# A change to a kernel

A Trainium2 kernel in raw Bass. Each change is traced through the code before it is run; then its result is given, and at the end why.

## The inputs

From the reference program:

~~~python
kernel_name = 'mk_gnn_preln_d2_gnn_r64_96c50f'
~~~

The reference program's inputs, by name, type and shape:

~~~text
x: float32 [50000, 128]
src: int32 [12500]
dst: int32 [12500]
edge_attr_128: float32 [12500, 128]
edge_weight1: float32 [12500, 1]
L0_gnn_W_in: float32 [128, 128]
L0_gnn_b_in: float32 [128]
L0_gnn_Wq: float32 [2, 128, 128]
L0_gnn_bq: float32 [2, 128]
L0_gnn_Wk: float32 [2, 128, 128]
L0_gnn_bk: float32 [2, 128]
L0_gnn_Wv: float32 [2, 128, 128]
L0_gnn_bv: float32 [2, 128]
L0_gnn_We: float32 [2, 1, 128]
L0_gnn_Wskip: float32 [2, 128, 128]
L0_gnn_bskip: float32 [2, 128]
L0_gnn_Wbeta: float32 [2, 384, 1]
L0_gnn_bn_gamma: float32 [2, 128]
L0_gnn_bn_beta: float32 [2, 128]
L1_gnn_u: float32 [64, 128]
L1_gnn_W1a: float32 [256, 256]
L1_gnn_b1a: float32 [256]
L1_gnn_W1b: float32 [256, 128]
L1_gnn_b1b: float32 [128]
L1_gnn_W2a: float32 [384, 256]
L1_gnn_b2a: float32 [256]
L1_gnn_W2b: float32 [256, 128]
L1_gnn_b2b: float32 [128]
~~~

## The kernel

This version passes the check below. Parts that the changes do not touch are left out, as marked.

~~~python
from collections import namedtuple
from contextlib import ExitStack, contextmanager
import concourse.bass as bass
from concourse import mybir
ALU = mybir.AluOpType
# ... lines 6 to 11 stand in the diff
CH = TILE * TILES
NCHUNK, ECHUNK = NODES // CH, EDGES // CH
SPLIT = 112
EPS = 1e-5
BIG = 1.0e37
MAPW = 16
NOWHERE = 1 << 20
AHEAD_CHUNKS = 4
AHEAD = 20
MAP0 = 12
def Group(**named):
    return namedtuple("Group", named)(**named)
def made(k):
    return k + AHEAD + 1
def pipeline(eng, n, unroll, stages, peel=0):
    head = max(lag for lag, _ in stages) + peel
    turns = (n - head) // unroll
    def peeled(t):
        for lag, stage in stages:
            if 0 <= t - lag < n:
                stage(t - lag, (t - lag) % unroll, (t - lag) // unroll)
    for t in range(head):
        peeled(t)
    with eng.Fori(0, turns) as i:
        for s in range(unroll):
            for lag, stage in stages:
                d = head + s - lag
                stage(unroll * i + d, d % unroll, i + d // unroll)
    for t in range(head + unroll * turns, n + head - peel):
        peeled(t)
def unrolled(n, ring, stages):
    for t in range(n + max(lag for lag, _ in stages)):
        for lag, stage in stages:
            if 0 <= t - lag < n:
                stage(t - lag, (t - lag) % ring, (t - lag) // ring)
@contextmanager
def phase(nc, name, also=()):
    sems, begin = [], []
    def sem(n, at=0):
        sems.append(nc.alloc_semaphore(f"{name}_{n}"))
        if at:
            begin.append((sems[-1], at))
        return sems[-1]
    def start(eng):
        for s, at in begin:
            eng.sem_inc(s, at)
    with ExitStack() as ctx:
        yield Group(
# ... lines 60 to 62 left out
            count=lambda n: sem(n),
# ... lines 64 to 97 left out
def norm_aggr(dve, st, mv, stats_seen, aggr_made):
    dve.sem_inc(stats_seen, 1)
    for j in range(st.shape[1]):
        last = dve.bn_aggr(mv[:, j], st[:, j])
    last.then_inc(aggr_made, 1)
def pair_stats(dve, x, st, sem):
    for t in range(0, x.shape[1], 2):
        last = dve.bn_stats(st[:, t:t + 2].rearrange("p t s -> p (t s)"), x[:, t:t + 2].rearrange("p t f -> p f t"))
    last.then_inc(sem, 1)
def norm_bias(dve, nb, mv, rstd, sem):
    dve.scalar_tensor_tensor(out=nb, in0=mv[:, :, 0], scalar=-1.0, in1=rstd, op0=ALU.mult, op1=ALU.mult).then_inc(sem, 1)
def norm_relu(act, xn, x, rstd, nb, sem):
    for j in range(x.shape[1]):
        last = act.activation(xn[:, j], x[:, j], ACT.Relu, bias=nb[:, j:j + 1], scale=rstd[:, j:j + 1])
    last.then_inc(sem, 1)
def to_T(pe, ps, rows, ident, sem):
    for j in range(TILES):
        last = pe.transpose(ps[:, j * TILE:(j + 1) * TILE], rows[:, j], ident[0:TILE, 0:TILE])
    last.then_inc(sem, 1)
def to_rows(pe, ps, t, ident, ordered, sem):
    for j in range(TILES):
        last = pe.transpose(ps[0:TILE, j * D:(j + 1) * D], tile_cols(t, j, ordered), ident[:])
    last.then_inc(sem, 1)
def first_layer_in(nc, a, w, scratch, early, edge):
    U, X, DST, SRC, HALF = 6, 18, 4, 5, TILES // 2
    chunks = NCHUNK + 2 * ECHUNK
    rounds = chunks // U
    with phase(nc, "first", (early.written, early.flagged)) as ph:
        index = ph.sb("index", [TILE, 2, 2, TILES], I32)
        x = ph.sb("x", [TILE, X, TILES, D])
        xn = ph.sb("xn", [TILE, 2, TILES, D])
        st = ph.sb("st", [TILE, 2, U * TILES, 3])
        rstd, nb = (ph.sb(n, [TILE, 2, U * TILES]) for n in ("rstd", "nb"))
        ve, half_bits, guess_bits = ph.sb("ve", [TILE, U * TILES]), ph.sb("half_bits", [TILE, U * TILES], I32), ph.sb("guess_bits", [TILE, U * TILES], I32)
        root, part = ph.sb("root", [TILE, 2, U * TILES]), ph.sb("part", [TILE, 2, U * TILES])
        h0, sig = ph.sb("h0", [128, 2, CH]), ph.sb("sig", [128, 2, CH])
        h1, y = ph.sb("h1", [128, DST, CH]), ph.sb("y", [128, SRC, CH])
        cont, ywn = ph.sb("cont", [128, 2, CH]), ph.sb("ywn", [128, CH])
        beta3, wskipT, gate_x, gate_cols = (ph.sb(n, [128, LAYERS, f]) for n, f in (("beta3", 3), ("wskipT", D), ("gate_x", D), ("gate_cols", 2)))
        ucol, b2a, w2u, ones = (ph.sb(n, [128, f]) for n, f in (("ucol", 1), ("b2a", 2), ("w2u", 256), ("ones", D)))
# ... lines 138 to 143 stand in the diff
        LOADED, LATER, GATE_STEPS = 16 * 9, 16 * 20, 4 * LAYERS + 5
        psT, psW, psX, psZ = ([ph.ps(f"{n}{s}") for s in range(2)] for n in ("psT", "psW", "psX", "psZ"))
        small, gate = psX[1], psZ[1]
        x_loaded = ph.loaded("x_loaded", X)
        index_loaded, flags_loaded = [ph.loaded(f"index_loaded{e}_", 2) for e in range(2)], ph.loaded("flags_loaded", 2)
        xd_stored = ph.stored("xd_stored", 2)
        h1_stored, y_stored = ph.stored("h1_stored", DST), ph.stored("y_stored", SRC)
        names = "stats rstd nb xn xn2 xT h0 w_in h1 xz sig y ystats ywn"
        m = Group(**{n: ph.stage(n + "_made") for n in names.split()})
        root_step = ph.count("root_step")
        x_full = lambda k: 32 if k % U < DST else 16 * TILES
        def chunk(k):
            q, r = k % U, k // U
            return (4 * r + q) * CH if q < DST else r * CH
        def h1_of(k):
            q, r = k % U, k // U
            return h1[:, q] if q < DST else (edge.hd if q == DST else edge.hs)[:, r]
        def kept(k, back=0):
            k -= back
            return made(5 * (k // U) + min(k % U, DST))
        with nc.Block() as block:
            @block.sync
            def _(sp):
                ph.start(sp)
                def load(k):
                    if k % U < DST:
                        hold(sp, ph.seen, m.xn, made(k - X))
                        hold(sp, ph.seen, m.xn2, made(k - X))
                        move_rows(sp, flat(x, k % X), rows_of(a["x"], chunk(k)), x_loaded[k % X])
                def load_index(k):
                    r, end = k // U, k % U - DST
                    if end < 0:
                        return
                    if r >= 2:
                        before = k - 2 * U
                        hold(sp, ph.seen, x_loaded[before % X], x_full(k) * (before // X + 1))
                    sp.dma_start(index[:, end, r % 2], index_slot(a["src" if end else "dst"], r * CH)).then_inc(index_loaded[end][r % 2], 16)
                def store_x(k):
                    if k % U == DST:
                        r = k // U
                        hold(sp, ph.seen, x_loaded[k % X], x_full(k) * (k // X + 1))
                        move_rows(sp, rows_of(scratch.xd, r * CH), flat(x, k % X), xd_stored[r % 2])
                def load_flags(k):
                    if k % U == DST:
                        r = k // U
                        if r == 0:
                            sp.wait_ge(early.flagged, 32)
                        hold(sp, ph.seen, m.ywn, made(r - 2))
                        sp.dma_start(cont[:, r % 2], run_row(scratch.ct, chunk(k) + 1)).then_inc(flags_loaded[r % 2], 16)
                def store_h(k):
                    q = k % U
                    if q < DST:
                        hold(sp, ph.seen, m.h1, made(k))
                        sp.dma_start(cols_of(scratch.hT, chunk(k)), h1[:, q]).then_inc(h1_stored[q], 16)
                def store_y(k):
                    q = k % U
                    if q != SRC:
                        hold(sp, ph.seen, m.y, kept(k))
                        sp.dma_start(cols_of(scratch.yT if q < DST else scratch.ywT, chunk(k)), y[:, q]).then_inc(y_stored[q], 16)
                def load_weights(k):
                    if k != DST:
                        return
                    sp.dma_start(w.W_in[:], a["L0_gnn_W_in"]).then_inc(loaded, 16)
                    for l in range(LAYERS):
                        sp.dma_start(w.Wskip[:, l], a["L0_gnn_Wskip"][l]).then_inc(loaded, 16)
                    sp.dma_start(w2u[:], a["L1_gnn_W2a"][256:384]).then_inc(loaded, 16)
                    for l in range(LAYERS):
                        sp.dma_start(w.Wq[:, l], a["L0_gnn_Wq"][l]).then_inc(later_loaded, 16)
                        sp.dma_start(w.Wk[:, l], a["L0_gnn_Wk"][l]).then_inc(later_loaded, 16)
                        sp.dma_start(w.Wv[:, l], a["L0_gnn_Wv"][l]).then_inc(later_loaded, 16)
                    for t, name in ((w.W1a, "W1a"), (w.W1b, "W1b"), (w.W2b, "W2b")):
                        sp.dma_start(t[:], a["L1_gnn_" + name].rearrange("(b k) m -> k b m", k=128)).then_inc(later_loaded, 16)
                    sp.dma_start(w.W2a[:], a["L1_gnn_W2a"][0:256].rearrange("(b k) m -> k b m", k=128)).then_inc(later_loaded, 16)
                def store_tables(k):
                    if k == 2 * U:
                        sp.wait_ge(flags_made, 1)
# ... lines 220 to 232 stand in the diff
                    for stored in sems:
                        sp.wait_ge(stored, 16 + 16 * rounds)
            @block.gpsimd
            def _(pool):
                last_node = pool.to_reg(NODES - 1)
                pool.memset(win[:], -1).then_inc(win_made, 1)
                pool.memset(ones[:], 1.0).then_inc(ones_made, 1)
                pool.memset(w.ident[:], 0.0).then_inc(ones_made, 1)
                pool.memset(w.heads[:], 0.0).then_inc(ones_made, 1)
                pool.memset(w.blocks[:], 0.0).then_inc(ones_made, 1)
                pool.memset(w.power[:], -0.5).then_inc(ones_made, 1)
                pool.memset(w.eps[:], EPS).then_inc(ones_made, 1)
                pool.memset(w.two[:], 2.0).then_inc(ones_made, 1)
                pool.wait_ge(ones_made, 7)
                pool.affine_select(out=w.ident[:], in_=w.ident[:], compare_op=ALU.not_equal, fill=1.0, base=0,
                                   pattern=[[-1, 128]], channel_multiplier=1).then_inc(ones_made, 1)
                def number_nodes(k):
                    if k == 3 * U:
                        pool.iota(ident_map[:], [[1, NODES // TILE], [0, MAPW]], base=0, channel_multiplier=NODES // TILE).then_inc(map_made, 1)
                def fetch(k):
                    r, q = k // U, k % U
                    if q < 2:
                        return
                    end, half = (q - 2) // 2, q % 2
                    to = r * U + DST + end
                    pool.wait_ge(index_loaded[end][r % 2], 16 * (r // 2) + 16)
                    pool.wait_ge(m.xn, made(to - X))
                    pool.wait_ge(m.xn2, made(to - X))
                    if end == 0:
                        pool.wait_ge(xd_stored[r % 2], 32 * (r // 2) + 16)
                    pool.sem_inc(ph.seen, 1)
                    for j in (2 * half, 2 * half + 1):
                        pool.indirect_dma_start(x[:, to % X, j], None, a["x"], bass.IndirectOffsetOnAxis(index[:, end, r % 2, j:j + 1], 0),
                                                bounds_check=last_node, oob_is_err=False).then_inc(x_loaded[to % X], 16)
                steps(chunks, [(0, fetch), (0, number_nodes)])
            @block.vector
            def _(dve):
                n = 0
                def after(ins):
                    nonlocal n
                    n += 1
                    ins.then_inc(root_step, 1)
                    dve.wait_ge(root_step, n)
                def stats(k):
                    q, r = k % U, k // U
                    dve.wait_ge(x_loaded[k % X], x_full(k) * (k // X + 1))
                    dve.wait_ge(m.nb, made(r - 2))
                    pair_stats(dve, x[:, k % X], st[:, r % 2, q * TILES:(q + 1) * TILES], m.stats)
                def make_gates(k):
                    if k != DST - 1:
                        return
                    g = 0
                    def next_gate(ins):
                        nonlocal g
                        g += 1
                        ins.then_inc(gate_step, 1)
                        dve.wait_ge(gate_step, g)
                    dve.wait_ge(loaded, LOADED)
                    dve.wait_ge(ones_made, 8)
                    for l in range(LAYERS):
                        next_gate(dve.tensor_tensor(gate_cols[:, l, 0:1], beta3[:, l, 0:1], beta3[:, l, 2:3], ALU.add))
                        next_gate(dve.tensor_tensor(gate_cols[:, l, 1:2], beta3[:, l, 1:2], beta3[:, l, 2:3], ALU.subtract))
                        next_gate(dve.tensor_scalar(w.gate_out[:, l], ones[:], gate_cols[:, l, 0:1], None, ALU.mult))
                        next_gate(dve.tensor_scalar(gate_x[:, l], ones[:], gate_cols[:, l, 1:2], None, ALU.mult))
                    next_gate(dve.tensor_scalar(w.minus[:], w.ident[:], -1.0, None, ALU.mult))
                    dve.wait_ge(products_made, 1)
                    next_gate(dve.tensor_copy(wskipT[:].rearrange("p l f -> p (l f)"), small[:, 0:LAYERS * D]))
                    for h in range(HEADS):
                        dve.memset(w.heads[h * HD:(h + 1) * HD, h * HD + 31:h * HD + 32], float(HD) ** -0.5)
# ... lines 302 to 307 stand in the diff
                    next_gate(dve.tensor_tensor(w.b2u[:], gate[:, 300:302], b2a[:], ALU.add))
                def make_ends(k):
                    if k == 3 * U:
                        after(dve.tensor_tensor(apart[:], win[:, 1:CH + 1], win[:, 2:CH + 2], ALU.not_equal))
                    elif k == 3 * U + 1:
                        after(dve.scalar_tensor_tensor(out=lifted[:], in0=win[:, 1:CH + 1], scalar=float(-NOWHERE), in1=apart[:], op0=ALU.add, op1=ALU.mult))
                    elif k == 3 * U + 2:
                        dve.tensor_scalar(endi[:], lifted[:], float(NOWHERE), None, ALU.add).then_inc(ends_made, 1)
                def guess_root(k):
                    if k % U != U - 1:
                        return
                    dve.wait_ge(m.stats, made(k))
                    after(dve.tensor_scalar(ve[:], st[:, k // U % 2, :, 2], 1.0 / D, EPS, ALU.mult, ALU.add))
                    after(dve.tensor_scalar(half_bits[:], ve[:].bitcast(I32), 1, None, ALU.logical_shift_right))
                    after(dve.tensor_scalar(guess_bits[:], half_bits[:], -1.0, float(0x5f3759df), ALU.mult, ALU.add))
                def newton(i):
                    def step(k):
                        if k % U != U - 1:
                            return
                        s = k // U % 2
                        guess = root[:, i - 1] if i else guess_bits[:].bitcast(F32)
                        after(dve.tensor_tensor(part[:, 0], ve[:], guess, ALU.mult))
                        after(dve.scalar_tensor_tensor(out=part[:, 1], in0=part[:, 0], scalar=-0.5, in1=guess, op0=ALU.mult, op1=ALU.mult))
                        if i == 2:
                            dve.wait_ge(m.xn, made(k - 2 * U))
                            dve.wait_ge(m.xn2, made(k - 2 * U))
                        after(dve.scalar_tensor_tensor(out=rstd[:, s] if i == 2 else root[:, i], in0=part[:, 1], scalar=1.5, in1=guess,
                                                       op0=ALU.add, op1=ALU.mult))
                        if i == 2:
                            dve.scalar_tensor_tensor(out=nb[:, s], in0=st[:, s, :, 1], scalar=-1.0, in1=rstd[:, s],
                                                     op0=ALU.mult, op1=ALU.mult).then_inc(m.nb, 1)
                    return step
                def make_xn(k):
                    q, s = k % U, k // U % 2
                    dve.wait_ge(m.nb, made(k // U))
                    dve.wait_ge(m.xT, made(k - 2))
                    for j in range(HALF):
                        i = q * TILES + j
                        last = dve.tensor_scalar(xn[:, k % 2, j], x[:, k % X, j], rstd[:, s, i:i + 1], nb[:, s, i:i + 1], ALU.mult, ALU.add)
                    last.then_inc(m.xn2, 1)
# ... lines 348 to 406 left out
            def _(act):
                with nc.allow_non_contiguous_dma(reason="one word a partition"):
# ... lines 409 to 415 left out
                    act.dma_start(win[1:ECHUNK - 1], bass.AP(d.tensor, d.offset + CH - 1, [[CH, ECHUNK - 2], [1, CH + 2]])).then_inc(dst_loaded, 16)
                    act.dma_start(win[0:1, 1:CH + 2], d[0:CH + 1].rearrange("(o e) -> o e", o=1)).then_inc(dst_loaded, 16)
                    act.dma_start(win[ECHUNK - 1:ECHUNK, 0:CH + 1], d[EDGES - CH - 1:EDGES].rearrange("(o e) -> o e", o=1)).then_inc(dst_loaded, 16)
# ... lines 419 to 440 left out
                def make_h1(k):
# ... lines 442 to 446 left out
                    elif k // U == MAP0:
                        act.wait_ge(early.written, 48)
# ... lines 449 to 456 left out
def batch_norm_space(ph):
    return Group(agg=ph.sb("bn_agg", [128, 3, 2]), sq=ph.sb("bn_sq", [128, 3]), tmp=ph.sb("bn_tmp", [128, 8]), rs=ph.sb("bn_rs", [128, 4]),
                 step=ph.count("bn_step"), powered=ph.count("bn_powered"))
BN_STEPS, BN_BEFORE_POWER = 16, 12
def batch_norm_scale(dve, w, l, b):
    n = 0
    ratio = EDGES / NODES
    agg, sq, tmp, rs = b.agg, b.sq, b.tmp, b.rs
    def after(ins):
        nonlocal n
        n += 1
        ins.then_inc(b.step, 1)
        dve.wait_ge(b.step, n)
    after(dve.bn_aggr(agg[:, 0], w.ystats[:]))
    after(dve.bn_aggr(agg[:, 1], w.wends[:]))
    after(dve.bn_aggr(agg[:, 2], w.ends[:]))
    after(dve.tensor_tensor(sq[:], agg[:, :, 0], agg[:, :, 0], ALU.mult))
    after(dve.tensor_tensor(sq[:], sq[:], agg[:, :, 1], ALU.add))
    after(dve.tensor_tensor(tmp[:, 0:1], agg[:, 1, 0:1], agg[:, 2, 0:1], ALU.subtract))
    after(dve.scalar_tensor_tensor(out=tmp[:, 1:2], in0=tmp[:, 0:1], scalar=ratio, in1=agg[:, 0, 0:1], op0=ALU.mult, op1=ALU.add))
    after(dve.tensor_tensor(tmp[:, 2:3], sq[:, 2:3], sq[:, 1:2], ALU.subtract))
    after(dve.scalar_tensor_tensor(out=tmp[:, 3:4], in0=tmp[:, 2:3], scalar=ratio, in1=sq[:, 0:1], op0=ALU.mult, op1=ALU.add))
    after(dve.tensor_tensor(tmp[:, 4:5], tmp[:, 1:2], tmp[:, 1:2], ALU.mult))
    after(dve.tensor_tensor(tmp[:, 5:6], tmp[:, 3:4], tmp[:, 4:5], ALU.subtract))
    after(dve.tensor_scalar(rs[:, 0:1], tmp[:, 5:6], 0.0, EPS, ALU.max, ALU.add))
    dve.wait_ge(b.powered, 1)
    after(dve.tensor_tensor(w.bn[:, 0:1], w.gamma[:, l:l + 1], rs[:, 1:2], ALU.mult))
    after(dve.tensor_scalar(w.bn_neg[:], w.bn[:, 0:1], -1.0, None, ALU.mult))
    after(dve.tensor_tensor(tmp[:, 6:7], tmp[:, 1:2], w.bn[:, 0:1], ALU.mult))
    after(dve.tensor_tensor(w.bn[:, 1:2], w.beta[:, l:l + 1], tmp[:, 6:7], ALU.subtract))
def batch_norm_power(pool, w, b):
    pool.wait_ge(b.step, BN_BEFORE_POWER)
    pool.tensor_tensor(b.rs[:, 1:2], b.rs[:, 0:1], w.power[:, 0:1], ALU.pow).then_inc(b.powered, 1)
def dense_second(nc, a, w, scratch, edge):
    U = 8
    with phase(nc, "second") as ph:
        yin = ph.sb("yin", [128, U, CH])
        hin = ph.sb("hin", [128, U, CH])
        h2 = ph.sb("h2", [128, 4, CH])
        rows = ph.sb("rows", [TILE, 6, TILES, D])
        y = ph.sb("y", [128, 8, CH])
        psR, psE, psXe, psZe = ph.ps("psR"), ph.ps("psE"), ph.ps("psXe"), ph.ps("psZe")
        psX = [ph.ps(f"psX{s}") for s in range(2)]
        psZ = [ph.ps(f"psZ{s}") for s in range(2)]
        y_loaded, h_loaded = ph.loaded("y_loaded", U // 2), ph.loaded("h_loaded", U // 2)
        rows_stored, rows_stored2 = (ph.stored(n, 3) for n in ("rows_stored", "rows_stored2"))
        y_stored = ph.stored("y_stored", 4)
        src, src_row = ph.sb("src", [TILE, NCHUNK], I32), w.src_row.rearrange("p c j -> p (c j)")
# ... lines 505 to 511 stand in the diff
        e_loaded, erows_stored = ph.loaded("e_loaded", 2), ph.stored("erows_stored", 2)
        e = Group(**{n: ph.stage(f"edge_{n}_made") for n in "yb bn bnw hn hw turned rows xz sig yw2 ywn ywstats init".split()})
        at = lambda c: ECHUNK - 1 - c
        def edges(stage, unit=4):
            def step(k, q, r):
                if k % unit == 0:
                    c = k // unit
                    stage(c, c % 2, c // 2)
            return step
        b = batch_norm_space(ph)
        with nc.Block() as block:
            @block.sync
            def _(sp):
                ph.start(sp)
                sp.dma_start(src.rearrange("p (c j) -> p c j", j=TILES), a["src"].rearrange("(c p j) -> p c j", p=TILE, j=TILES)).then_inc(src_loaded, 16)
                def load(t, q, r):
                    hold(sp, ph.seen, m.h2, made(2 * t + 1 - U))
                    sp.dma_start(pair_cols(yin, q), cols_of(scratch.yT, t * 2 * CH, 2 * CH)).then_inc(y_loaded[q], 16)
                    sp.dma_start(pair_cols(hin, q), cols_of(scratch.hT, t * 2 * CH, 2 * CH)).then_inc(h_loaded[q], 16)
                def store_rows(t, q, r):
                    hold(sp, ph.seen, m.rows, made(2 * t + 1))
                    dst, s = pair_rows(scratch.h2, t * 2 * CH), t % 3
                    sp.dma_start(dst[0:SPLIT], pair(rows, s)[0:SPLIT]).then_inc(rows_stored[s], 16)
                    sp.dma_start(dst[SPLIT:TILE], pair(rows, s)[SPLIT:TILE]).then_inc(rows_stored2[s], 16)
                def store_y(t, q, r):
                    hold(sp, ph.seen, m.y, made(2 * t + 1))
                    sp.dma_start(cols_of(scratch.yT, t * 2 * CH, 2 * CH), pair_cols(y, t % 4)).then_inc(y_stored[t % 4], 16)
# ... lines 539 to 545 stand in the diff
                unrolled(NCHUNK // 2, U // 2, [(0, load), (2, edges(load_edges, 2)), (5, store_rows), (6, edges(store_edges, 2)), (6, store_y)])
                for s in range(2):
                    sp.wait_ge(erows_stored[s], 16 + 32 * len(range(s, ECHUNK, 2)))
                for sems in (rows_stored, rows_stored2, y_stored):
                    for q in range(len(sems)):
                        sp.wait_ge(sems[q], 16 + 16 * len(range(q, NCHUNK // 2, len(sems))))
            @block.scalar
            def _(act):
                act.wait_ge(b.step, BN_STEPS)
                def bn(k, q, r):
                    act.wait_ge(y_loaded[q // 2], 16 * r + 16)
                    act.activation(yin[:, q], yin[:, q], ACT.Relu, bias=w.bn[:, 1:2], scale=w.bn[:, 0:1]).then_inc(m.bn, 1)
                def make_rows(k, q, r):
                    act.wait_ge(m.turned, made(k))
                    act.wait_ge(rows_stored[k // 2 % 3], 16 * (k // 6) + 16)
                    act.wait_ge(rows_stored2[k // 2 % 3], 16 * (k // 6) + 16)
                    act.copy(flat(rows, k % 6), psR[0:TILE]).then_inc(m.rows, 1)
                def make_sig(k, q, r):
                    act.wait_ge(m.xz, made(k))
                    act.wait_ge(m.ystats, made(k - 8))
                    act.wait_ge(y_stored[k // 2 % 4], 16 * (k // 8) + 16)
                    act.activation(y[:, k % 8], psZ[q % 2][:, 0:CH], ACT.Sigmoid, bias=w.gate_b[:, 1:2]).then_inc(m.sig, 1)
                def edges_bn(c, s, r):
                    act.wait_ge(e_loaded[s], 32 * r + 32)
                    act.wait_ge(e.yb, made(c))
                    act.wait_ge(e.hn, made(c - 1))
                    act.activation(eact[:], eyb[:, s], ACT.Relu, bias=w.bn[:, 1:2], scale=w.bn[:, 0:1]).then_inc(e.bn, 1)
                    act.activation(eyw[:, s], eyw[:, s], ACT.Relu, bias=w.bn[:, 1:2], scale=w.bn[:, 0:1]).then_inc(e.bnw, 1)
                def edges_sig(c, s, r):
                    act.wait_ge(e.turned, made(c))
                    act.wait_ge(erows_stored[s], 32 * r + 16)
                    act.copy(flat(erows, s), psE[0:TILE]).then_inc(e.rows, 1)
                    act.wait_ge(e.xz, made(c))
                    act.activation(eyw[:, s], psZe[:, 0:CH], ACT.Sigmoid, bias=w.gate_b[:, 1:2]).then_inc(e.sig, 1)
                unrolled(NCHUNK, U, [(3, make_sig), (0, bn), (3, make_rows), (3, edges(edges_bn)), (6, edges(edges_sig))])
            @block.gpsimd
            def _(pool):
                batch_norm_power(pool, w, b)
                last_node = pool.to_reg(NODES - 1)
                def look_up(k, q, r):
# ... lines 586 to 592 left out
            def _(dve):
# ... lines 594 to 613 left out
                def spread(c, s, r):
                    dve.wait_ge(e_loaded[s], 32 * r + 32)
                    dve.wait_ge(e.yb, made(c - 1))
                    dve.wait_ge(e.bn, made(c - 2))
                    dve.tensor_tensor_scan(eyb[:, s, ::-1], econt[:, s, ::-1], yd[:, at(c), ::-1], eyb[:, 1 - s, 0:1],
                                           ALU.mult, ALU.subtract).then_inc(e.yb, 1)
                def edges_h(c, s, r):
                    dve.wait_ge(e.bnw, made(c))
                    dve.tensor_tensor(eyw[:, s], eyw[:, s], hd[:, at(c)], ALU.add).then_inc(e.hw, 1)
                    dve.wait_ge(e.bn, made(c))
                    dve.wait_ge(e.hw, made(c))
                    dve.tensor_tensor(hd[:, at(c)], eact[:], hd[:, at(c)], ALU.add).then_inc(e.hn, 1)
                def edges_y(c, s, r):
                    dve.wait_ge(e.sig, made(c))
                    dve.scalar_tensor_tensor(out=eyw[:, s], in0=psXe[:, 0:CH], scalar=w.bskip[:, 1:2],
                                             in1=eyw[:, s], op0=ALU.add, op1=ALU.mult).then_inc(e.yw2, 1)
                    dve.wait_ge(e.yw2, made(c))
                    dve.scalar_tensor_tensor(out=eyw[:, s], in0=econt[:, s], scalar=-1.0, in1=eyw[:, s], op0=ALU.add, op1=ALU.mult).then_inc(e.ywn, 1)
                    dve.wait_ge(e.ywn, made(c))
                    dve.bn_stats(w.wends[:, c * 6:c * 6 + 6], eyw[:, s]).then_inc(e.ywstats, 1)
                dve.memset(eyb[:, 1, 0:1], 0.0).then_inc(e.init, 1)
# ... lines 635 to 639 left out
            def _(pe):
# ... lines 641 to 648 left out
                def turn_edges(c, s, r):
                    pe.wait_ge(e.hn, made(c))
                    pe.wait_ge(e.rows, made(c - 1))
                    to_rows(pe, psE, hd[:, at(c)], w.ident, True, e.turned)
                    pe.wait_ge(e.hw, made(c))
                    pe.wait_ge(e.yw2, made(c - 1))
                    pe.matmul(psZe[:, 0:CH], w.gate_h[:, 1], eyw[:, s], start=True, stop=True)
                    pe.matmul(psXe[:, 0:CH], w.Wskip[:, 1], eyw[:, s], start=True, stop=True).then_inc(e.xz, 1)
                unrolled(NCHUNK, U, [(2, skip), (2, turn), (5, edges(turn_edges))])
def dense_last(nc, a, w, scratch, out, ahead):
    U = 8
    with phase(nc, "last") as ph:
# ... lines 661 to 685 left out
        e_loaded, e_stored = ph.loaded("e_loaded", 2), ph.stored("e_stored", 2)
        e = Group(**{n: ph.stage(f"edge_{n}_made") for n in "bn h3 turned rows".split()})
        e_col = lambda c: (ECHUNK - 1) * CH - c * CH
# ... lines 689 to 694 left out
        with nc.Block() as block:
            @block.sync
            def _(sp):
# ... lines 698 to 714 left out
                def load_edges(c, s, r):
                    hold(sp, ph.seen, e.rows, made(c - 2))
                    sp.dma_start(eyn[:, s], cols_of(scratch.ydT, e_col(c))).then_inc(e_loaded[s], 16)
                    sp.dma_start(ehd[:, s], cols_of(scratch.hdT, e_col(c))).then_inc(e_loaded[s], 16)
                    move_rows(sp, flat(exd, s), rows_of(scratch.xd, e_col(c)), e_loaded[s])
                def store_edges(c, s, r):
                    hold(sp, ph.seen, e.rows, made(c))
                    move_rows(sp, rows_of(scratch.x1, NODES + (ECHUNK - 1) * CH - c * CH), flat(erows, s), e_stored[s])
                unrolled(NCHUNK // 2, U // 2, [(0, load), (2, edges(load_edges, 2)), (4, store_x1), (6, edges(store_edges, 2)), (9, store_o)])
                for s in range(2):
                    sp.wait_ge(e_stored[s], 16 + 32 * len(range(s, ECHUNK, 2)))
# ... lines 726 to 731 left out
            def _(act):
# ... lines 733 to 753 left out
                def edges_bn(c, s, r):
                    act.wait_ge(e_loaded[s], 64 * r + 64)
# ... lines 756 to 759 left out
            def _(pool):
# ... lines 761 to 770 left out
                for s in range(2):
                    pool.wait_ge(e_stored[s], 16 + 32 * len(range(s, ECHUNK, 2)))
# ... lines 773 to 775 left out
                last_row = pool.to_reg(NODES + EDGES - 1)
# ... lines 777 to 874 left out
def compact_flags(scratch):
    t = scratch.ct[0:1, 0:CH + 1]
    return bass.AP(t.tensor, t.offset, [[CH, ECHUNK], [1, CH + 1]])
def run_row(table, col0):
    return table[0:1, bass.ds(col0, CH)].to_broadcast([128, CH])
def cont_window(scratch, col0):
    return scratch.ct[0:1, col0:col0 + CH + 1].to_broadcast([128, CH + 1])
def attention(nc, a, w, scratch, l, edge):
    U, C = 4, ECHUNK
    EARLY = C if l else 10
    with phase(nc, f"att{l}") as ph:
# ... lines 886 to 907 left out
        win_loaded, made_first = ph.count("win_loaded"), ph.count("made_first")
        idx_loaded, moved = ph.loaded("idx_loaded", U), ph.loaded("moved", U)
        if l == 0:
            idx = ph.sb("idx", [TILE, C, TILES], I32)
            er = ph.sb("er", [TILE, C, TILES, MAPW], I32)
        else:
            rows = ph.sb("rows", [TILE, U, TILES, D])
        hd_stored, yd_stored = ph.count("hd_stored"), ph.count("yd_stored")
        names = "xT hs qk qs kj prod score weight spread v vs pv o xz gated xo sig dx gx y yn ystats"
        m = Group(**{n: ph.stage(n + "_made") for n in names.split()})
        compact, shifted, exps_made = (ph.count(n) for n in ("compact_step", "shifted", "exps_made"))
        counted, rcnt_stored = ph.count("counted"), ph.count("rcnt_stored")
        LAST = C - 1
        with nc.Block() as block:
            @block.sync
            def _(sp):
# ... lines 924 to 927 left out
                def load_index(k):
# ... lines 929 to 931 left out
                    sp.dma_start(idx[:, k], index_slot(scratch.end_index, k * CH)).then_inc(idx_loaded[q], 16)
# ... lines 933 to 963 left out
                if l == 1:
                    sp.wait_ge(counted, 1)
                    sp.dma_start(scratch.rcnt.rearrange("o (c e) -> (o c) e", e=CH), bwd[0:C]).then_inc(rcnt_stored, 16)
# ... lines 967 to 1024 left out
            def _(pool):
                last_row = pool.to_reg(NODES + EDGES - 1 if l else NODES - 1)
# ... lines 1027 to 1074 left out
            def _(dve):
# ... lines 1076 to 1138 left out
                def count(k):
                    nonlocal before
                    if k == 15:
                        after(dve.memset(ex[:], 1.0))
                        after(dve.tensor_tensor_scan(fwd[:], cont[:, 0:CH], ex[:], 0.0, ALU.mult, ALU.add))
                    elif k == 16:
                        before, _ = across(fwd, zsum, through, ALU.add)
                    elif k == 17:
                        after(dve.scalar_tensor_tensor(out=run[:], in0=hflag[:], scalar=before, in1=fwd[:], op0=ALU.mult, op1=ALU.add))
                        dve.reciprocal(bwd[:], run[:]).then_inc(counted, 1)
                before = None
                steps(C, [(0, product), (0, prepare)] + [(0, count)] * l)
# ... lines 1151 to 1208 left out
def edge_last(nc, a, w, scratch, out, ahead):
    U, X = 4, 2 * AHEAD_CHUNKS
    N2 = 2 * TILES
    with phase(nc, "elast", ahead.x_loaded + ahead.moved) as ph:
# ... lines 1213 to 1218 left out
        ends = ph.sb("ends", [TILE, U, TILES], I32)
# ... lines 1220 to 1227 left out
        cont, rcnt = ph.sb("cont", [128, U, CH]), ph.sb("rcnt", [128, U, CH])
# ... lines 1229 to 1241 left out
        with nc.Block() as block:
            @block.sync
            def _(sp):
# ... lines 1245 to 1254 left out
                def load_run(k, q, r):
                    hold(sp, ph.seen, m.mean, made(k - U))
                    sp.dma_start(cont[:, q], run_row(scratch.ct, k * CH)).then_inc(run_loaded[q], 16)
                    sp.dma_start(rcnt[:, q], run_row(scratch.rcnt, k * CH)).then_inc(run_loaded[q], 16)
                def load_ends(k, q, r):
                    if not (isinstance(r, int) and r == 0):
                        hold(sp, ph.seen, placed[q], per * r)
                    sp.dma_start(ends[:, q], index_slot(scratch.end_index, k * CH)).then_inc(ends_loaded[q], 16)
                unrolled(ECHUNK, U, [(0, load), (4, load_attr), (4, load_run), (9, load_ends)])
            @block.gpsimd
            def _(pool):
                last_row = pool.to_reg(NODES + EDGES - 1)
# ... lines 1267 to 1276 left out
                unrolled(ECHUNK, U, [(0, fetch), (12, place)])
                for q in range(U):
                    pool.wait_ge(placed[q], per * len(range(q, ECHUNK, U)))
            @block.vector
            def _(dve):
# ... lines 1282 to 1303 left out
                def total(k, q, r):
# ... lines 1305 to 1311 left out
                    dve.tensor_tensor(from_edge(mean[:, s]), by_row(tot[:, s]), by_row(rcnt[:, q]), ALU.mult).then_inc(m.mean, 1)
# ... lines 1313 to 1322 left out
                unrolled(ECHUNK, U, [(2, bias), (0, stats), (6, output), (3, add_bias), (4, total), (5, half2), (3, half)])
            @block.tensor
            def _(pe):
# ... lines 1326 to 1362 left out
                    pe.wait_ge(m.mean, made(k))
                    pe.wait_ge(m.hid20, made(k - 1))
                    pe.wait_ge(m.hid21, made(k - 1))
                    for h in range(2):
                        pe.matmul(psG[h][:, 0:CH], w.W2a[:, 0, h * 128:(h + 1) * 128], g[:, q, 0], start=True, stop=False)
                        last = pe.matmul(psG[h][:, 0:CH], w.W2a[:, 1, h * 128:(h + 1) * 128], mean[:, q % 2], start=False, stop=True)
                    last.then_inc(m.hidden2, 1)
                unrolled(ECHUNK, U, [(3, turn), (6, output), (4, message), (3, turn_attr), (5, hidden2), (3, hidden)])
            @block.scalar
            def _(act):
                def deviation(k, q, r):
                    act.wait_ge(m.stats, made(k))
                    act.wait_ge(m.rstd, made(k - U))
                    act.activation(sd[:, q], st[:, q, :, 2], ACT.Sqrt, bias=w.eps[0:TILE, 0:1], scale=1.0 / D).then_inc(m.sd, 1)
                def make_xn(k, q, r):
                    act.wait_ge(m.nb, made(k))
                    act.wait_ge(m.xT, made(k - 2))
                    norm_relu(act, xn[:, q % 2], x_of(k), rstd[:, q], nb[:, q], m.xn)
                def make_g(k, q, r):
                    act.wait_ge(m.xT, made(k))
                    act.wait_ge(m.hidden2, made(k - U))
                    act.activation(g[:, q, 0], psT[0][:, 0:CH], ACT.Identity)
                    act.activation(g[:, q, 1], psT[1][:, 0:CH], ACT.Identity).then_inc(m.g, 1)
                def make_msg(k, q, r):
                    act.wait_ge(m.psm, made(k))
                    act.wait_ge(m.tot, made(k - 2))
                    act.activation(by_edge(msg[:, q % 2]), by_tile(psM), ACT.Identity, bias=w.b1b[:, 0:1]).then_inc(m.msg, 1)
                def make_eT(k, q, r):
                    act.wait_ge(m.eaT, made(k))
                    act.wait_ge(m.hidden, made(k - 2))
                    act.activation(eT[:, q % 2], psT[0][:, 0:CH], ACT.Identity).then_inc(m.eT, 1)
                def half(k, q, r):
                    act.wait_ge(m.hidden, made(k))
                    act.wait_ge(m.psm, made(k - 2))
                    act.activation(hid[:, q % 2, 0], psH[0][:, 0:CH], ACT.Relu, bias=w.b1a[:, 0:1]).then_inc(m.hid0, 1)
                def half2(k, q, r):
                    act.wait_ge(m.hidden2, made(k))
                    act.wait_ge(m.o_ps, made(k - 2))
                    act.activation(hid2[:, q % 2, 0], psG[0][:, 0:CH], ACT.Relu, bias=w.b2u[:, 0:1]).then_inc(m.hid20, 1)
                unrolled(ECHUNK, U, [(3, make_g), (2, make_xn), (4, make_msg), (3, make_eT), (5, half2), (3, half), (1, deviation)])
# ... lines 1403 to 1409 stand in the diff
        xd=dram("xd_rows", (EDGES, D)), x1d=dram("x1d_rows", (EDGES, D)),
        hdT=dram("hdT", (128, EDGES)), ydT=dram("ydT", (128, EDGES)),
        ywT=dram("ywT", (128, EDGES)))
    with ExitStack() as ctx:
        sb = lambda n, s, d=F32: ctx.enter_context(nc.sbuf_tensor(n, s, d))
        L = LAYERS
        w = Group(
            W_in=sb("W_in", [128, D]), Wq=sb("Wq", [128, L, D]), Wk=sb("Wk", [128, L, D]), Wv=sb("Wv", [128, L, D]),
            Wskip=sb("Wskip", [128, L, D]), We=sb("We", [1, L, D]), We_col=sb("We_col", [128, L]), gate_h=sb("gate_h", [128, L, D]),
            gate_out=sb("gate_out", [128, L, D]), heads=sb("heads", [128, D + 32]), blocks=sb("blocks", [128, D]), ident=sb("ident", [128, 128]), minus=sb("minus", [128, 128]),
            W1a=sb("W1a", [128, 2, 256]), W1b=sb("W1b", [128, 2, D]), W2a=sb("W2a", [128, 2, 256]),
            W2b=sb("W2b", [128, 2, D]), b_in=sb("b_in", [128, 1]), bq=sb("bq", [128, L]), bk=sb("bk", [128, L]),
            bv=sb("bv", [128, L]), bskip=sb("bskip", [128, L]), gamma=sb("gamma", [128, L]), beta=sb("beta", [128, L]),
            gate_b=sb("gate_b", [128, L]), b1a=sb("b1a", [128, 2]),
            b1b=sb("b1b", [128, 1]), b2u=sb("b2u", [128, 2]), b2b=sb("b2b", [TILE, D]),
            power=sb("power", [128, 2 * TILES]), eps=sb("eps", [128, 2 * TILES]), two=sb("two", [128, 1]),
            ystats=sb("ystats", [128, 6 * NCHUNK]), ends=sb("ends", [128, 6 * ECHUNK]), wends=sb("wends", [128, 6 * ECHUNK]),
            bn=sb("bn", [128, 2]), bn_neg=sb("bn_neg", [128, 1]),
            src_row=sb("src_row", [TILE, ECHUNK, TILES], I32))
        with ExitStack() as resident:
            kept = lambda n, s, d=F32: resident.enter_context(nc.sbuf_tensor(n, s, d))
            edge = Group(hd=kept("hd", [128, ECHUNK, CH]), hs=kept("hs", [128, ECHUNK, CH]))
            map_words = edge.hd[0:TILE, MAP0:ECHUNK].rearrange("p c e -> p (c e)")[:, 0:NODES // TILE * MAPW].bitcast(I32)
            early = Group(ident_map=map_words.rearrange("p (n w) -> p n w", w=MAPW),
                          written=nc.alloc_semaphore("maps_written"), flagged=nc.alloc_semaphore("flags_written"))
            first_layer_in(nc, a, w, scratch, early, edge)
            attention(nc, a, w, scratch, 0, edge)
            dense_second(nc, a, w, scratch, edge)
            attention(nc, a, w, scratch, 1, edge)
        with ExitStack() as both:
            outer = lambda n, s, d=F32: both.enter_context(nc.sbuf_tensor("ahead_" + n, s, d))
            sems = lambda n: [nc.alloc_semaphore(f"ahead_{n}{q}") for q in range(AHEAD_CHUNKS)]
            ahead = Group(x=outer("x", [TILE, AHEAD_CHUNKS, 2 * TILES, D]),
                          x_loaded=sems("x_loaded"), moved=sems("moved"))
            dense_last(nc, a, w, scratch, out, ahead)
            edge_last(nc, a, w, scratch, out, ahead)
_INS = ['x', 'src', 'dst', 'edge_attr_128', 'edge_weight1', 'L0_gnn_W_in', 'L0_gnn_b_in', 'L0_gnn_Wq', 'L0_gnn_bq',
        'L0_gnn_Wk', 'L0_gnn_bk', 'L0_gnn_Wv', 'L0_gnn_bv', 'L0_gnn_We', 'L0_gnn_Wskip', 'L0_gnn_bskip',
        'L0_gnn_Wbeta', 'L0_gnn_bn_gamma', 'L0_gnn_bn_beta', 'L1_gnn_u', 'L1_gnn_W1a', 'L1_gnn_b1a', 'L1_gnn_W1b',
        'L1_gnn_b1b', 'L1_gnn_W2a', 'L1_gnn_b2a', 'L1_gnn_W2b', 'L1_gnn_b2b']
# ... lines 1450 to 1463 left out
~~~

## The check

Each version is built for the chip and then run in the instruction-level simulator with its race detector on. The run must end, and the outputs must be finite and agree with the reference within bounds. A version can fail by a data race, a semaphore race, a deadlock, NaN or inf, wrong values, a read of memory that it has not written, or a refusal by the build. The simulator fills memory that was never written with NaN and refuses most reads of bytes that still belong to an earlier tile.

## Change 1, to the kernel above

~~~diff
--- before.py
+++ after.py
@@ -6,6 +6,7 @@
 ACT = mybir.ActivationFunctionType
 F32 = mybir.dt.float32
 I32 = mybir.dt.int32
+B16 = mybir.dt.bfloat16
 NODES, EDGES, D, HEADS, LAYERS = 50000, 12500, 128, 4, 2
 HD = D // HEADS
 TILE, TILES = 125, 4
@@ -138,6 +139,7 @@
         win = ph.sb("win", [ECHUNK, CH + 2], I32)
         apart, lifted, endi = ph.sb("apart", [ECHUNK, CH]), ph.sb("lifted", [ECHUNK, CH]), ph.sb("endi", [ECHUNK, CH], I32)
         flags, ident_map = ph.sb("flags", [ECHUNK, CH + 1]), early.ident_map
+        flags16 = ph.sb("flags16", [ECHUNK, CH + 1], B16)
         loaded, later_loaded, dst_loaded = ph.count("loaded"), ph.count("later_loaded"), ph.count("dst_loaded")
         ones_made, win_made, map_made, flags_made = (ph.count(n) for n in ("ones_made", "win_made", "map_made", "flags_made"))
         gate_step, products_made, ends_made = ph.count("gate_step"), ph.count("products_made"), ph.count("ends_made")
@@ -220,13 +222,16 @@
                         sp.dma_start(scratch.ct[0:1, 0:EDGES].rearrange("o (c e) -> (o c) e", e=CH), flags[:, 0:CH]).then_inc(early.flagged, 16)
                         sp.dma_start(scratch.ct[0:1, EDGES:EDGES + 1], flags[ECHUNK - 1:ECHUNK, CH:CH + 1]).then_inc(early.flagged, 16)
                     elif k == 5 * U:
+                        sp.wait_ge(flags_made, 2)
+                        sp.dma_start(scratch.ct16[0:1, 0:EDGES].rearrange("o (c e) -> (o c) e", e=CH), flags16[:, 0:CH]).then_inc(early.written, 16)
+                        sp.dma_start(scratch.ct16[0:1, EDGES:EDGES + 1], flags16[ECHUNK - 1:ECHUNK, CH:CH + 1]).then_inc(early.written, 16)
                         sp.wait_ge(ends_made, 1)
                         sp.dma_start(scratch.end_index.rearrange("(c e) -> c e", e=CH), endi[:]).then_inc(early.written, 16)
                         sp.wait_ge(map_made, 1)
                         move_rows(sp, scratch.node_map.rearrange("(p n) w -> p (n w)", p=TILE), ident_map[:].rearrange("p n w -> p (n w)"), early.written)
                 steps(chunks, [(-6, load_index), (0, load), (0, load_weights), (0, store_tables), (3, store_x), (11, load_flags), (17, store_h), (20, store_y)])
                 sp.wait_ge(later_loaded, LATER)
-                sp.wait_ge(early.written, 48)
+                sp.wait_ge(early.written, 80)
                 for s in range(2):
                     sp.wait_ge(xd_stored[s], 16 + 32 * len(range(s, ECHUNK, 2)))
                 for sems in (h1_stored, y_stored):
@@ -302,6 +307,7 @@
                         dve.memset(w.blocks[h * HD:(h + 1) * HD, h * HD:(h + 1) * HD], 1.0)
                     dve.wait_ge(dst_loaded, 48)
                     dve.tensor_tensor(flags[:], win[:, 1:CH + 2], win[:, 0:CH + 1], ALU.is_equal).then_inc(flags_made, 1)
+                    dve.tensor_tensor(flags16[:], win[:, 1:CH + 2], win[:, 0:CH + 1], ALU.is_equal).then_inc(flags_made, 1)
                     dve.wait_ge(products_made, 2)
                     next_gate(dve.tensor_copy(w.gate_h[:].rearrange("p l f -> p (l f)"), gate[:, 0:LAYERS * D]))
                     next_gate(dve.tensor_copy(w.gate_b[:], gate[:, LAYERS * D:LAYERS * D + LAYERS]))
@@ -505,7 +511,8 @@
         si, entry = ph.sb("si", [TILE, U, 1], I32), ph.sb("entry", [TILE, U, MAPW], I32)
         src_loaded, looked_up = ph.count("src_loaded"), ph.loaded("looked_up", U)
         m = Group(**{n: ph.stage(n + "_made") for n in "si row bn h2 turned rows xz sig y ystats".split()})
-        eyw, econt, eyb = (ph.sb(n, [128, 2, CH]) for n in ("eyw", "econt", "eyb"))
+        eyw, eyb = (ph.sb(n, [128, 2, CH]) for n in ("eyw", "eyb"))
+        econt = ph.sb("econt", [128, 2, CH], B16)
         eact = ph.sb("eact", [128, CH])
         hd, yd = edge.hd, edge.hs
         erows = ph.sb("erows", [TILE, 2, TILES, D])
@@ -539,7 +546,7 @@
                 def load_edges(c, s, r):
                     hold(sp, ph.seen, e.ywstats, made(c - 2))
                     sp.dma_start(eyw[:, s], cols_of(scratch.ywT, at(c) * CH)).then_inc(e_loaded[s], 16)
-                    sp.dma_start(econt[:, s], run_row(scratch.ct, at(c) * CH + 1)).then_inc(e_loaded[s], 16)
+                    sp.dma_start(econt[:, s], run_row(scratch.ct16, at(c) * CH + 1)).then_inc(e_loaded[s], 16)
                 def store_edges(c, s, r):
                     hold(sp, ph.seen, e.rows, made(c))
                     move_rows(sp, rows_of(scratch.h2, NODES + at(c) * CH), flat(erows, s), erows_stored[s])
@@ -1403,7 +1410,7 @@
 def program(nc, a, out):
     dram = lambda n, s, d=F32: nc.dram_tensor(n, s, d, kind="Internal").ap()
     scratch = Group(
-        ct=dram("ct", (1, EDGES + 1)), rcnt=dram("rcnt", (1, EDGES)), end_index=dram("end_index", (EDGES,), I32),
+        ct=dram("ct", (1, EDGES + 1)), ct16=dram("ct16", (1, EDGES + 1), B16), rcnt=dram("rcnt", (1, EDGES)), end_index=dram("end_index", (EDGES,), I32),
         node_map=dram("node_map", (NODES, MAPW), I32),
         hT=dram("hT", (128, NODES)), yT=dram("yT", (128, NODES)),
         h2=dram("h2_rows", (NODES + EDGES, D)), x1=dram("x1_rows", (NODES + EDGES, D)),
~~~

### Trace

1. Hunks in order.
 - `B16` names bfloat16.
 - `flags16`: SBUF, [25, 501] bf16, phase "first".
 - `store_tables` at `k == 5 * U`: a wait for `flags_made` 2, then two DMAs to `scratch.ct16`, each adding 16 to `early.written`, ahead of the `end_index` and `node_map` stores.
 - The sync engine's closing wait on `early.written` goes from 48 to 80.
 - `make_gates`: a second `is_equal` into `flags16`, raising `flags_made`.
 - Phase "second": `econt` becomes bf16.
 - `load_edges` reads `scratch.ct16`.
 - `ct16` is declared in DRAM as (1, 12501) bf16.

2. Space in phase "first", bytes per partition. CH = 500, NCHUNK = 100, ECHUNK = 25.
 - `index` 64, `x` 18*4*128*4 = 36864, `xn` 4096, `st` 576, `rstd` and `nb` 384, `ve` and the two bit buffers 288, `root` and `part` 384: 42656.
 - `h0` and `sig` 8000, `h1` 8000, `y` 10000, `cont` 4000, `ywn` 2000: 74656.
 - `beta3` through `ones` 3636, `win` 2008, the three end buffers 6000, `flags` 2004: 88304. `flags16` adds 1002: 89306.
 - The `w` group comes to 20680 and `edge.hd` with `edge.hs` to 100000.
 - The total is 209986 against about 212,800 (about 208 KiB), so about 2,800 bytes remain. Small padding per tensor should fit; the printed lines give no refusal.

3. Is `flags16` legal and written in time? Its inputs are `win[:, 1:CH + 2]` and `win[:, 0:CH + 1]`, SBUF int32, both from partition 0. The output is SBUF bf16, and the values 0 and 1 are exact there. The instruction sits behind `dve.wait_ge(dst_loaded, 48)`, so all three window loads have landed. The -1 border comes from the same memset as for `flags`.

4. `flags_made` now counts to 2. Both increments come from the Vector engine, one in-order queue: `flags` first, `flags16` second. The wait for 1 at `k == 2 * U` therefore means `flags`, and the new wait for 2 means both. `make_gates` runs whole at k = 3 on the vector side. Its waits are on weights and products loaded or made before k = 30 on the sync queue: `load_weights` is issued at k = 4. No cycle through the new wait appears.

5. The new stores: `flags16[:, 0:CH]` fills 25 rows of 500, columns 0 to 12499. `flags16[24:25, 500:501]` fills column 12500. Source and destination are both bf16, so no cast is asked of a sync DMA. The last read, for c = 0, has at(0) = 24 and covers columns 12001 to 12500: in bounds and written. For c = 24, at = 0 and it covers columns 1 to 500.

6. The reader in phase "second": `run_row(scratch.ct16, at(c) * CH + 1)` into `econt[:, s]`, bf16 to bf16, 16 on `e_loaded[s]`, with `eyw` giving 32 per turn as the waits ask. The sync engine waited `early.written` for 80 before leaving phase "first". Contributions: `ct16` 32, `end_index` 16, `node_map` through `move_rows`. The old total of 48 less 16 leaves 32 for `move_rows`. The sum is 80, so that final wait covers every DMA.

7. The consumers of `econt`: `tensor_tensor_scan` reads it as in0 with fp32 in1, and `scalar_tensor_tensor` reads it as in0. The Vector engine converts streams to fp32, so 0 and 1 survive exactly. All start at partition 0. Writing `econt` again for c waits for `ywstats` of c - 2, which follows both readers. That part holds.

8. Who else waits on `early.written`? The scalar engine, in `make_h1`: `elif k // U == MAP0: act.wait_ge(early.written, 48)`. The diff does not touch it. Its purpose follows from `map_words = edge.hd[0:TILE, MAP0:ECHUNK]`: `ident_map` is an alias over `edge.hd` from chunk 12 on, and the `node_map` store reads it. `h1_of(k)` with q = DST and r = 12 gives `edge.hd[:, 12]`, so the first activation there overwrites map words.

9. Count it before the change: `end_index` 16 plus `node_map` 32 = 48, so reaching 48 required all three DMAs and only one set of increments could meet it. After the change five DMAs add 16 each: `ct16` body, `ct16` last word, `end_index`, and the two halves of `node_map`. The value 48 is met by any three of the five. In the sync queue's issue order the first three are exactly 32 + 16 = 48 with neither map half finished.

10. Does anything else order the map DMAs before chunk r = 12? They are issued at k = 30 on the sync queue, while the first overwrite is at chunk 76. Later sync loads feed `x_loaded`, which leads to the scalar engine, but that only orders their issue. The Trainium skill's DMA page says DMAs on one engine or queue are not ordered in completion and that the completion semaphore is the ordering available. No printed wait between k = 30 and chunk 76 names the map's completion: `h1_stored` and `y_stored` belong to other DMAs, and the wait for 80 is on the sync engine after its whole loop. The lines of `make_h1` around the wait are left out, but the wait itself is printed with 48.

11. Consequence: at k // U == 12 the wait has ambiguous satisfiers. It can pass on `ct16` and `end_index` increments, perhaps while a map half still reads `edge.hd[0:125, 12:]`, and the activation then writes those bytes. In practice the DMAs have long finished by then, so values would probably be right and no NaN would arise. The fault is one of ordering, which the race detector judges.

12. Weighing: space, dtypes, coverage of `ct16` and the final wait all close. The stale threshold 48 in `make_h1` does not. It comes first as a wait that different unordered increments can meet, then perhaps as a write to `edge.hd` unordered with the DMA read of `ident_map`. Because the ambiguity sits in the wait itself, ahead of the write, a semaphore race is forecast, with a data race on `edge.hd` the nearest alternative.

Verdict before the run: it fails with a semaphore race (chance of passing: 5 in 100).

### Result

The version failed with a semaphore race.

~~~text
SemaphoreRace: Activation (I-8209) waits for semaphore $100 maps_written >= 48, which can be met by SP (I-329) (incremented it to 16), SP (I-330) (incremented it to 32), SP (I-332) (incremented it to 48) and also by SP (I-332) (incremented it to 48), SP (I-334) (incremented it to 64), SP (I-335) (incremented it to 80): on hardware the wait may pass after either.
~~~

## Trying a fix

Steps 8 to 11 found this: the Activation wait on `maps_written` is the unedited 48 in `make_h1`. The message pairs I-329, I-330 and I-332 reaching 48 with I-332, I-334 and I-335 reaching 80. The wait must count all five DMAs, hence 80.

~~~diff
--- before.py
+++ after.py
@@ -452,5 +452,5 @@
                         act.wait_ge(h1_stored[q], 16 * (k // U) + 16)
                     elif k // U == MAP0:
-                        act.wait_ge(early.written, 48)
+                        act.wait_ge(early.written, 80)
                     act.activation(h1_of(k), psW[k % 2][:, 0:CH], ACT.Relu, bias=w.b_in[:, 0:1]).then_inc(m.h1, 1)
                 def make_sig(k):
~~~

With 80 awaited, only all five increments of 16 meet the wait, so both halves of the map store have finished before `edge.hd` is overwritten. All five are issued at chunk step 30 and none depends on chunk 76, so no deadlock is expected. The closing sync wait already says 80. What remains is a fault the first one hid, in the bf16 scan or in a left-out line; that risk is small. Chance of passing: 90 in 100.

The patched version passed the check.

The run confirms that `act.wait_ge(early.written, 80)` ends the semaphore race, and that no second fault showed behind it; the patched version was not run on a chip. The patch cures the fault and keeps all of the change. It gives up a little freedom: at `MAP0` the scalar engine now also waits for the two `ct16` stores, which do not touch `edge.hd`. No other printed wait on `early.written` needs mending.

## Why change 1 failed

The message names a wait that different increments can meet. An increment that a wait does not count is safe when it is ordered after the wait, or after the increments that the wait counted. Among equal DMA increments it races when it is ordered after neither, as here: the message lets the last two DMAs stand in for the `ct16` stores, and nothing held them back until the wait had passed. Before the change `end_index` once and `move_rows` twice made exactly 48, so the wait needed all three, and that protected this line.

The wait itself is exposed on a chip: it could pass on the two `ct16` stores and `end_index`, which say nothing of the map store. `ident_map` is an alias of `edge.hd` from chunk `MAP0`. Whether an early overwrite could follow is not settled here. Within one ring a later packet's write comes after an earlier packet's read, so later x loads, whose completion the scalar engine's work depends on, may already order the map's reads. That needs those loads to cover every ring of the map store, and the lines of `move_rows` are left out.

The trace in hindsight. The forecast was right, and by the real cause. Steps 8 and 9 decided it. One slip, harmless: step 5, "The last read, for c = 0". c = 0 is the first trip, reading the highest columns, 12001 to 12500; c = 24 is last. Step 10 also goes too far where it says that the later sync loads only order their issue: within one ring, a later load's write comes after the map store's read. This leaves the wait on 48 as ambiguous as before.

Step 8 inferred the wait's purpose with lines of `make_h1` left out; the message confirms the wait and its engine, and the context of the patch prints the write to `h1_of(k)` right after it. Step 11's "the DMAs have long finished by then" is a guess. Step 2's total of 209986 bytes recounts correctly, and the version was built and reached the race detector, which settles the space doubt. The overwrite of step 11, which step 12 names as a possible data race, was never reported, so the runs do not tell whether it was there; in the patched version the wait for 80 rules it out, since it requires both map moves.

To carry over. When a change adds DMA increments to an existing semaphore, find every wait on it on every engine, and check that each added increment is counted by the wait, or is ordered after the wait or after the increments that the wait counts; correcting the final wait alone is not enough.
